# Self- and cross-attention layer with top-two expert routing and combination

A Trainium2 kernel in raw Bass, and a series of changes to it. Each change is traced through the code, then its result is given.

`attention` runs 32 batches in slots: slot i handles SELF scores of batch i and CROSS scores of batch i-1, while the other kind's last scored batch goes through its later stages. Each half of a slot has eight duos, and PE, ACT and DVE run matching `emit` loops, DVE counting heads as p from 0 to 15; the Pool engine pads and masks operands and makes some of the norm terms. PSUM holds two banks of scores (`ps_s`), two in `ps_e`, and four work banks (`ps_w`) that all side work shares in the fixed rotation of `uses` and `bank_of`. `take_bank` makes PE wait for the semaphore count of a bank's last reader, and explicit semaphores with counts per batch order everything else. `experts` and `combine` then process the routed rows through DRAM.

## The inputs

The reference program's inputs, by name, type and shape:

~~~text
x: float32 [32, 256, 256]
ctx_1024: float32 [32, 256, 256]
mask_Bx1x1xS2_ik0: int32 [32, 1, 1, 256]
L0_attn_wq: float32 [256, 256]
L0_attn_wk: float32 [256, 256]
L0_attn_wv: float32 [256, 256]
L0_xattn_Wq: float32 [256, 256]
L0_xattn_bq: float32 [256]
L0_xattn_Wk: float32 [256, 256]
L0_xattn_bk: float32 [256]
L0_xattn_Wv: float32 [256, 256]
L0_xattn_bv: float32 [256]
L0_xattn_Wo: float32 [256, 256]
L0_xattn_bo: float32 [256]
L0_ffn_router_w: float32 [256, 8]
L0_ffn_router_b: float32 [8]
L0_ffn_w1: float32 [8, 256, 1024]
L0_ffn_b1: float32 [8, 1024]
L0_ffn_w2: float32 [8, 1024, 256]
L0_ffn_b2: float32 [8, 256]
~~~

## The kernel

This version passes the check below. Parts that the changes do not touch are left out, as marked.

~~~python
from contextlib import ExitStack
import numpy as np
import concourse.bass as bass
from concourse import mybir
F32 = mybir.dt.float32
BF16 = mybir.dt.bfloat16
U32 = mybir.dt.uint32
I32 = mybir.dt.int32
ALU = mybir.AluOpType
ACT = mybir.ActivationFunctionType
AX = mybir.AxisListType
P = 128
D = 256
H = 16
R = D // H
S = 256
T2 = S // P
KD = D // P
STRIP = 32
MASK_ROW, MAX_ROW = R, R + 1
SCORE_ROWS, SHIFT_ROWS = R + 1, R + 2
SCALE = 1.0 / 4.0
MASK_VALUE = -1.0e9 / SCALE
EPS = 1e-5
HG = 4
GROUPS_OF_4 = H // HG
DUOS = H // 2
S_BANKS, W_BANKS = 2, 4
SELF, CROSS = 0, 1
Q, K = 0, 1
E = 8
F = 1024
TOP = 2
TILES = 32 * T2
TOKENS = 32 * S
CAP = -(-32 * S * 5 // (E * 4))
ROWS = E * CAP
SKIP = 4 * ROWS
CT = 5
CHUNK = CT * P
CHUNKS = ROWS // CHUNK
HALF = CHUNK // 2
FT = F // P
GT = 8
GROUPS = TILES // GT
SPARE = CAP // P
ROW = D + 2
def s_bank(T, p):
    return p % S_BANKS
def shifted_head(p):
    return p ^ 2
class Steps:
    def __init__(self, sem, per):
        self.sem, self.per = sem, per
    def count(self, b, k=None):
        return b * self.per + (self.per if k is None else k)
    def due(self, b, k=None):
        value = self.count(b, k)
        return not isinstance(value, int) or value > 0
class Drams:
    def __init__(self):
        self.slots = self.sums = None
    def make(self, nc):
        self.slots = nc.dram_tensor("slot_rows_dram", (ROWS, ROW), F32).ap()
        self.sums = nc.dram_tensor("sums_dram", (TOKENS + SPARE * P, D), F32).ap()
DRAMS = Drams()
class Tally:
    def __init__(self):
        self.n = 0
    def one(self):
        self.n += 1
        return self.n
def attention(nc, x_rows, x_cols, ctx_cols, mask_cols, w_self, w_cross, biases, tables, router, x2_out,
# ... lines 74 to 76 left out
    with ctx:
        def sb(name, shape, dt=F32):
            return ctx.enter_context(nc.sbuf_tensor(name, shape, dt))
        def steps(name, per):
            return Steps(ctx.enter_context(nc.semaphore(name)), per)
        def both(name, per_self, per_cross=None):
            return [steps(name + "_self", per_self), steps(name + "_cross", per_cross or per_self)]
# ... lines 84 to 156 left out
        ps_s = ctx.enter_context(nc.psum_tensor("ps_s", [P, S_BANKS, T2, S], F32))
        ps_e = ctx.enter_context(nc.psum_tensor("ps_e", [P, 2, T2, S], F32))
        ps_w = ctx.enter_context(nc.psum_tensor("ps_w", [P, W_BANKS, 512], F32))
# ... lines 160 to 178 left out
        slots_zero = ctx.enter_context(nc.semaphore("slots_zero"))
# ... lines 180 to 183 left out
        pad = both("pad", 2, 5)
        tr_mm = both("tr_mm", 4)
        tr_ev = both("tr_ev", 4)
        s_mm = both("s_mm", DUOS)
        s_max = both("s_max", H)
        neg_mm = both("neg_mm", 2)
        neg_ev = both("neg_ev", 2)
        e_mm = both("e_mm", DUOS)
        e_exp = both("e_exp", H)
        pv_mm = both("pv_mm", H // HG)
        pv_ev = both("pv_ev", H // HG)
        o_mm = both("o_mm", 2)
        ln = both("ln", 12, 11)
        ln_r = both("ln_r", 2)
        col_mm = both("col_mm", 1)
        col_ev = both("col_ev", 1)
        proj_mm = steps("proj_mm", 1)
        x1b_made = steps("x1b_made", 1)
        x2T_mm = steps("x2T_mm", 1)
        x2T_ev = steps("x2T_ev", 1)
        r_mm = steps("r_mm", 1)
        r_ev = steps("r_ev", 1)
        fences = {e: ctx.enter_context(nc.semaphore("fence_" + e)) for e in ("pool", "dve")}
        loop_first = 4
        def slots_of(emit, eng):
            def step(i):
                emit(i, SELF, CROSS, i, i - 2)
                emit(i, CROSS, SELF, i - 1, i)
            last_full = NB - 2
            for i in range(loop_first):
                step(i)
            with eng.Fori(loop_first, last_full + 1) as i:
                step(i)
            for i in range(last_full + 1, NB + 3):
                step(i)
        def there(b):
            return not isinstance(b, int) or 0 <= b < NB
        def before(T, b):
            other = b - 2 if T == SELF else b + 1
            return min(other, NB - 1) if isinstance(other, int) else other
        def by_head(a, t):
            return a[:, t, :].rearrange("p (m r) -> p m r", r=R)
        def max_columns(X, p):
            g, j = divmod(p, HG)
            return smax[X][:, :].rearrange("p (f j g t) -> p f j g t", f=2, j=HG, g=2)[:, g // 2, j:j + 2, g % 2, :]
        at = [dict(out_rows=1, x2_columns=3, project=(1, 1, 5, 5), values=(3, 3), columns=4, route=7,
                   stack_k=7, stack_q=7),
              dict(out_rows=1, project=(1, 1, 3, 3), columns=3, values=(5, 5), count=5, project_out=5,
                   stack_k=7, stack_q=7)]
        MAX1, STACK_K1, STACK_Q1, MAX0 = 1, 1, 1, 5
        uses = []
        for X, Y, oX, oY in ((SELF, CROSS, 0, -2), (CROSS, SELF, -1, 0)):
            a = at[X]
            for m in range(DUOS):
                if m == 0:
                    uses.append(("pv", X, 3, oX - 1))
                elif m % 2 == 0:
                    uses.append(("pv", Y, m // 2 - 1, oY))
                if m == a["out_rows"]:
                    uses += [("out_rows", X, 0, oX - 1), ("out_rows", X, 1, oX - 1)]
                if m == MAX1:
                    uses.append(("max_rows", Y, 1, oY))
                if m == STACK_K1:
                    uses.append(("stack_k", X, 1, oX))
                if m == STACK_Q1:
                    uses.append(("stack_q", X, 1, oX))
                if m == a.get("x2_columns"):
                    uses.append(("x2_columns", CROSS, 0, -3))
                for n in (0, 2):
                    if m == a["project"][n]:
                        uses.append(("project", Y, n // 2, oY + 1))
                if m == a["columns"]:
                    uses.append(("columns", X, 0, oX - 1))
                if m == a["values"][0]:
                    uses.append(("values", X, 0, oX))
                if m == a.get("project_out"):
                    uses.append(("project_out", CROSS, 0, oX - 1))
                if m == MAX0:
                    uses.append(("max_rows", X, 0, oX))
                if m == a.get("count"):
                    uses.append(("count", CROSS, 0, -3))
                if m == a["stack_k"]:
                    uses.append(("stack_k", Y, 0, oY + 1))
                if m == a["stack_q"]:
                    uses.append(("stack_q", Y, 0, oY + 1))
                if m == a.get("route"):
                    uses.append(("route", CROSS, 0, -3))
        bank_of = {use[:3]: n % W_BANKS for n, use in enumerate(uses)}
        def bank(name, T, k=0):
            return bank_of[name, T, k]
        def work(name, T, k=0):
            return ps_w[:, bank(name, T, k), :]
        def reader(name, T, b, k=0):
            return {
                "pv": (pv_ev[T], b, k + 1), "out_rows": (ln[T], b, 2 + 2 * k), "values": (v_ev[T], b, 1),
                "columns": (col_ev[T], b, 1), "project_out": (ln[CROSS], b, 5), "x2_columns": (x2T_ev, b, 1),
                "route": (r_ev, b, 1), "count": (count_ev, b, 2),
                "project": (qk_ev[T], b, (k + 1) * qk_ev[T].per // T2), "max_rows": (neg_ev[T], b, k + 1),
                "stack_k": (tr_ev[T], b, 2 * k + 1), "stack_q": (tr_ev[T], b, 2 * k + 2),
            }[name]
        def readers_after(i):
            return {bank(name, T, k): reader(name, T, i + o, k) for name, T, k, o in uses}
        block = ctx.enter_context(nc.Block())
        def load_src(sp, T, b):
            cols = (x_cols, ctx_cols)[T]
            if isinstance(b, int) and b == 0:
                a = cols[0:1]
            else:
                a = cols[bass.ds(b, 1)]
            sp.dma_start(src[T][:, :, :], a.rearrange("b (k p) s -> p (b k) s", p=P)).then_inc(src_in[T].sem, 16)
        def load_res(sp, b):
            a = x_rows[0:1] if isinstance(b, int) and b == 0 else x_rows[bass.ds(b, 1)]
            sp.dma_start(x_res[:, :, :], a.rearrange("b (t p) d -> p (b t) d", p=P)).then_inc(res_in.sem, 16)
# ... lines 297 to 332 left out
            def store_x2(b):
                sp.wait_ge(ln[CROSS].sem, ln[CROSS].count(b))
                if x2_sent.due(b - 1):
                    sp.wait_ge(x2_sent.sem, x2_sent.count(b - 1))
                sp.dma_start(DRAMS.sums[bass.ds(b * S, S), :].rearrange("(t p) d -> p t d", p=P),
                             x2[:, :, :]).then_inc(x2_sent.sem, 16)
# ... lines 339 to 364 left out
        def _(pe):
# ... lines 366 to 370 left out
            def take_bank(name, T, b, k=0):
                n = bank(name, T, k)
                if n in held:
                    steps_of, at_b, at_k = held[n]
                    pe.wait_ge(steps_of.sem, steps_of.count(at_b, at_k))
                held[n] = reader(name, T, b, k)
            def values(X, b, t):
                if t == 0:
                    pe.wait_ge(src_in[X].sem, src_in[X].count(b))
                    take_bank("values", X, b)
                for k in range(KD):
                    mm = nc.tensor.matmul(work("values", X)[:, t * D:(t + 1) * D], src[X][:, k, t * P:(t + 1) * P],
                                          wv[X][:, k, :], start=(k == 0), stop=(k == KD - 1))
                if t == T2 - 1:
                    mm.then_inc(v_mm[X].sem, 1)
            def project(Y, b, n):
                half, piece = divmod(n, 2)
                if piece == 0:
                    take_bank("project", Y, b, half)
                if n == 0:
                    pe.wait_ge(src_in[Y].sem, src_in[Y].count(b))
                out = work("project", Y, half)
                if Y == SELF:
                    mm = nc.tensor.matmul(out, src[SELF][:, piece, half * P:(half + 1) * P], wqk[SELF][:, piece, :],
# ... lines 395 to 405 left out
            def make_stack(name, Y, b, half):
                part = K if name == "stack_k" else Q
                if Y == CROSS and part == Q:
                    pe.wait_ge(qk_ev[CROSS].sem, qk_ev[CROSS].count(b))
# ... lines 410 to 419 left out
            def strip(h, rows):
                return slice(STRIP * (h % HG), STRIP * (h % HG) + rows)
# ... lines 422 to 462 left out
            def with_values(Y, b, g):
# ... lines 464 to 473 left out
                mm.then_inc(pv_mm[Y].sem, 1)
            def out_rows(X, b, t):
                pe.wait_ge(pv_ev[X].sem, pv_ev[X].count(b))
                take_bank("out_rows", X, b, t)
                for g in range(4):
                    mm = nc.tensor.transpose(work("out_rows", X, t)[:, g * P:(g + 1) * P], outT[X][:, g, t * P:(t + 1) * P], ident[:, :])
                mm.then_inc(o_mm[X].sem, 1)
            def columns(X, b):
                pe.wait_ge(ln[X].sem, ln[X].count(b, 12 if X == SELF else 4))
                take_bank("columns", X, b)
                rows = x1 if X == SELF else att2
                for k in range(KD):
                    for t in range(T2):
                        mm = nc.tensor.transpose(work("columns", X)[:, k * S + t * P:k * S + (t + 1) * P],
                                                 rows[:, t, k * P:(k + 1) * P], ident[:, :])
                mm.then_inc(col_mm[X].sem, 1)
            def project_out(b):
                pe.wait_ge(col_ev[CROSS].sem, col_ev[CROSS].count(b))
                take_bank("project_out", CROSS, b)
                for t in range(T2):
                    for k in range(KD):
                        mm = nc.tensor.matmul(work("project_out", CROSS)[:, t * D:(t + 1) * D],
                                              attT[:, k, t * P:(t + 1) * P], wo[:, k, :],
                                              start=(k == 0), stop=(k == KD - 1))
                mm.then_inc(proj_mm.sem, 1)
            def x2_columns(b):
                pe.wait_ge(ln[CROSS].sem, ln[CROSS].count(b))
                take_bank("x2_columns", CROSS, b)
                for k in range(KD):
                    for t in range(T2):
                        mm = nc.tensor.transpose(work("x2_columns", CROSS)[:, k * S + t * P:k * S + (t + 1) * P],
                                                 x2[:, t, k * P:(k + 1) * P], ident[:, :])
                mm.then_inc(x2T_mm.sem, 1)
            def route(b):
                pe.wait_ge(x2T_ev.sem, x2T_ev.count(b))
                take_bank("route", CROSS, b)
                for t in range(T2):
                    for k in range(KD):
                        mm = nc.tensor.matmul(work("route", CROSS)[:, t * 8:(t + 1) * 8], x2T[:, k, t * P:(t + 1) * P],
                                              rw[:, k, :], start=(k == 0), stop=(k == KD - 1))
                mm.then_inc(r_mm.sem, 1)
# ... lines 515 to 524 left out
            def max_rows(X, b, half):
                pe.wait_ge(s_max[X].sem, s_max[X].count(b, H // 2 * (half + 1)))
                take_bank("max_rows", X, b, half)
                nc.tensor.transpose(work("max_rows", X, half)[0:H, 0:P], smax[X][:, H * half:H * (half + 1)],
                                    ident[:, :]).then_inc(neg_mm[X].sem, 1)
            def emit(i, X, Y, bX, bY):
                if X == SELF and (not isinstance(i, int) or loop_first <= i < NB):
                    held.update(readers_after(i - 1))
                a = at[X]
                for m in range(DUOS):
                    duo(X, bX, Y, bY, m)
                    if m == 0 and there(bX - 1):
                        with_values(X, bX - 1, 3)
                    elif m > 0 and m % 2 == 0 and there(bY):
                        with_values(Y, bY, m // 2 - 1)
                    if there(bX - 1) and m == a["out_rows"]:
                        out_rows(X, bX - 1, 0)
                        out_rows(X, bX - 1, 1)
                    if there(bY) and m == MAX1:
                        max_rows(Y, bY, 1)
                    if there(bX) and m == STACK_K1:
                        make_stack("stack_k", X, bX, 1)
                    if there(bX) and m == STACK_Q1:
                        make_stack("stack_q", X, bX, 1)
                    if there(i - 3) and m == a.get("x2_columns"):
                        x2_columns(i - 3)
                    for n in range(4):
                        if there(bY + 1) and m == a["project"][n]:
                            project(Y, bY + 1, n)
                    if there(bX - 1) and m == a["columns"]:
                        columns(X, bX - 1)
                    for t in range(T2):
                        if there(bX) and m == a["values"][t]:
                            values(X, bX, t)
                    if there(bX - 1) and m == a.get("project_out"):
                        project_out(bX - 1)
                    if there(bX) and m == MAX0:
                        max_rows(X, bX, 0)
                    if there(i - 3) and m == a.get("count"):
                        count(i - 3)
                    if there(bY + 1) and m == a["stack_k"]:
                        make_stack("stack_k", Y, bY + 1, 0)
                    if there(bY + 1) and m == a["stack_q"]:
                        make_stack("stack_q", Y, bY + 1, 0)
                    if there(i - 3) and m == a.get("route"):
                        route(i - 3)
            for n in range(4):
                project(SELF, 0, n)
            make_stack("stack_k", SELF, 0, 0)
            make_stack("stack_q", SELF, 0, 0)
            slots_of(emit, pe)
        @block.scalar
        def _(act):
            def stack_columns(name, Y, b, half):
                part = K if name == "stack_k" else Q
                act.wait_ge(tr_mm[Y].sem, tr_mm[Y].count(b, 2 * half + (1 if part == K else 2)))
                if part == K and e_mm[Y].due(b - 1, 4 * half + 4):
# ... lines 582 to 598 left out
            def out_columns(Y, b, g):
                act.wait_ge(pv_mm[Y].sem, pv_mm[Y].count(b, g + 1))
                if g == 0:
                    if o_mm[Y].due(b - 1):
                        act.wait_ge(o_mm[Y].sem, o_mm[Y].count(b - 1))
                nc.scalar.copy(outT[Y][:, g, :], work("pv", Y, g)[:, 0:S]).then_inc(pv_ev[Y].sem, 1)
            def max_rows(X, b, half):
                act.wait_ge(neg_mm[X].sem, neg_mm[X].count(b, half + 1))
                if max_in[X].due(b - 1):
                    act.wait_ge(max_in[X].sem, max_in[X].count(b - 1))
                nc.scalar.copy(nrows[X][half][:, :], work("max_rows", X, half)[0:H, 0:P]).then_inc(neg_ev[X].sem, 1)
            def columns(X, b):
                act.wait_ge(col_mm[X].sem, col_mm[X].count(b))
                if X == SELF:
# ... lines 613 to 617 left out
                nc.scalar.copy((x1T if X == SELF else attT)[:, :, :],
                               work("columns", X).rearrange("p (k s) -> p k s", k=KD)).then_inc(col_ev[X].sem, 1)
            def x2_columns(b):
                act.wait_ge(x2T_mm.sem, x2T_mm.count(b))
                if r_mm.due(b - 1):
                    act.wait_ge(r_mm.sem, r_mm.count(b - 1))
                nc.scalar.copy(x2T[:, :, :], work("x2_columns", CROSS).rearrange("p (k s) -> p k s", k=KD)).then_inc(x2T_ev.sem, 1)
            def gates(b):
                act.wait_ge(top.sem, top.count(b))
                if chose.due(b - 1):
                    act.wait_ge(chose.sem, chose.count(b - 1))
                nc.scalar.activation(grown[:, :, :], below[:, :, :], ACT.Exp).then_inc(grew.sem, 1)
            def rows_to_send(b):
                act.wait_ge(ln[CROSS].sem, ln[CROSS].count(b))
                if gone.due(b - 1):
                    act.wait_ge(gone.sem, gone.count(b - 1))
                for c in range(TOP):
                    nc.scalar.copy(send[:, c, :, 0:D], x2[:, :, :]).then_inc(rows_sent.sem, 1)
            def emit(i, X, Y, bX, bY):
                a = at[X]
                for m in range(DUOS):
                    if there(bY):
# ... lines 640 to 642 left out
                    elif m > 0 and m % 2 == 0 and there(bY):
                        out_columns(Y, bY, m // 2 - 1)
                    if there(bY) and m == MAX1:
                        max_rows(Y, bY, 1)
                    if there(bX) and m == STACK_K1:
                        stack_columns("stack_k", X, bX, 1)
                    if there(bX) and m == STACK_Q1:
                        stack_columns("stack_q", X, bX, 1)
                    if there(i - 3) and m == a.get("x2_columns"):
                        x2_columns(i - 3)
                    if there(bX - 1) and m == a["columns"]:
                        columns(X, bX - 1)
                    if there(bX) and m == MAX0:
                        max_rows(X, bX, 0)
                    if there(i - 3) and X == SELF and m == 5:
                        rows_to_send(i - 3)
                    if there(i - 3) and X == CROSS and m == 1:
                        gates(i - 3)
                    if there(bY + 1) and m == a["stack_k"]:
                        stack_columns("stack_k", Y, bY + 1, 0)
                    if there(bY + 1) and m == a["stack_q"]:
                        stack_columns("stack_q", Y, bY + 1, 0)
            stack_columns("stack_k", SELF, 0, 0)
            stack_columns("stack_q", SELF, 0, 0)
            slots_of(emit, act)
        @block.vector
        def _(dve):
# ... lines 670 to 691 left out
            def maxima(X, b, p):
                dve.wait_ge(s_mm[X].sem, s_mm[X].count(b, p // 2 + 1))
                if p % (H // 2) == 0:
                    if neg_mm[X].due(b - 1, p // (H // 2) + 1):
                        dve.wait_ge(neg_mm[X].sem, neg_mm[X].count(b - 1, p // (H // 2) + 1))
                nc.vector.tensor_reduce(max_columns(X, p), ps_s[:, :, :, :], AX.X, ALU.max)\
                  .then_inc(s_max[X].sem, 2)
            def values(X, b):
                dve.wait_ge(v_mm[X].sem, v_mm[X].count(b))
                if pv_mm[X].due(b - 1):
                    dve.wait_ge(pv_mm[X].sem, pv_mm[X].count(b - 1))
                rows = work("values", X).rearrange("p (t h r) -> p t h r", t=T2, h=H)
                if X == SELF:
                    nc.vector.tensor_copy(val[X][:, :, :, 0:R], rows).then_inc(v_ev[X].sem, 1)
                else:
                    bias = bias_v[:, :].rearrange("p (h r) -> p h r", h=H).unsqueeze(1).to_broadcast([P, T2, H, R])
                    nc.vector.tensor_tensor(val[X][:, :, :, 0:R], rows, bias, ALU.add).then_inc(v_ev[X].sem, 1)
            def cross_part(b, half):
                part = (K, Q)[half]
                dve.wait_ge(qk_mm[CROSS].sem, qk_mm[CROSS].count(b, half + 1))
                rows = work("project", CROSS, half).rearrange("p (t h r) -> p t h r", t=T2, h=H)
                bias = bias_qk[:, part * D:(part + 1) * D].rearrange("p (h r) -> p h r", h=H).unsqueeze(1)\
                    .to_broadcast([P, T2, H, R])
                if part == K:
                    if pad[CROSS].due(b - 1):
                        dve.wait_ge(pad[CROSS].sem, pad[CROSS].count(b - 1))
                    out = keys[:, :, :].rearrange("p t (h r) -> p t h r", h=H)
                else:
                    if tr_mm[CROSS].due(b - 1):
                        dve.wait_ge(tr_mm[CROSS].sem, tr_mm[CROSS].count(b - 1))
                    out = padded[CROSS][:, :, Q, :, 0:R]
                nc.vector.tensor_tensor(out, rows, bias, ALU.add).then_inc(qk_ev[CROSS].sem, 1)
            def turn(b, t):
                dve.wait_ge(qk_mm[SELF].sem, qk_mm[SELF].count(b, t + 1))
                if pad[SELF].due(b - 1):
                    dve.wait_ge(pad[SELF].sem, pad[SELF].count(b - 1))
                pairs = work("project", SELF, t).rearrange("p (h c r) -> p h c r", c=2, r=R // 2)
                cos = rope_c[:, t, :].unsqueeze(1).to_broadcast([P, 2 * 2 * H, R // 2])
                sin = rope_s[:, t, :].unsqueeze(1).to_broadcast([P, 2 * H, R // 2])
                nc.vector.tensor_tensor(qk[:, t, :].rearrange("p (m r) -> p m r", r=R // 2),
                                        work("project", SELF, t).rearrange("p (m r) -> p m r", r=R // 2), cos, ALU.mult)\
                  .then_inc(qk_ev[SELF].sem, 1)
                turned = rot[:, t, :].rearrange("p (h c r) -> p h c r", c=2, r=R // 2)
                nc.vector.scalar_tensor_tensor(turned[:, :, 0, :], pairs[:, :, 1, :], -1.0, sin, ALU.mult, ALU.mult)\
                  .then_inc(qk_ev[SELF].sem, 1)
                nc.vector.tensor_tensor(turned[:, :, 1, :], pairs[:, :, 0, :], sin, ALU.mult).then_inc(qk_ev[SELF].sem, 1)
# ... lines 738 to 746 left out
            def normalise(X, b, rows, out):
                s = ln[X]
                dve.wait_ge(ln_r[X].sem, ln_r[X].count(b))
                for t in range(T2):
                    nc.vector.tensor_scalar(out[:, t, :], rows[:, t, :], mv[X][:, t, 0:1], rstd[X][:, t:t + 1],
                                            ALU.subtract, ALU.mult).then_inc(s.sem, 1)
            def divide(X, b, t):
                s, dst = ln[X], (att, att2)[X]
                dve.wait_ge(o_mm[X].sem, o_mm[X].count(b, t + 1))
                heads = work("out_rows", X, t).rearrange("p (h r) -> p h r", h=H)
                if t == 0:
                    if col_mm[X].due(b - 1):
                        dve.wait_ge(col_mm[X].sem, col_mm[X].count(b - 1))
                    if s.due(b - 1):
                        dve.wait_ge(s.sem, s.count(b - 1))
                    if ln[1 - X].due(before(X, b)):
                        dve.wait_ge(ln[1 - X].sem, ln[1 - X].count(before(X, b), 4))
                nc.vector.reciprocal(rden[:, t, :], heads[:, :, R]).then_inc(s.sem, 1)
                dve.wait_ge(s.sem, s.count(b, 2 * t + 1))
                nc.vector.tensor_tensor(dst[:, t, :].rearrange("p (h r) -> p h r", h=H), heads[:, :, 0:R],
                                        rden[:, t, :].unsqueeze(2).to_broadcast([P, H, R]), ALU.mult)\
                  .then_inc(s.sem, 1)
            def first_norm(b):
                dve.wait_ge(res_in.sem, res_in.count(b))
                dve.wait_ge(ln[SELF].sem, ln[SELF].count(b, 4))
                for t in range(T2):
                    nc.vector.tensor_tensor(y[:, t, :], att[:, t, :], x_res[:, t, :], ALU.add).then_inc(ln[SELF].sem, 1)
                mean_and_variance(SELF, b, 6, y, stats)
            def first_normed(b):
                if col_mm[SELF].due(b - 1):
                    dve.wait_ge(col_mm[SELF].sem, col_mm[SELF].count(b - 1))
                if x1b_made.due(b - 1):
                    dve.wait_ge(x1b_made.sem, x1b_made.count(b - 1))
                normalise(SELF, b, y, x1)
            def second_norm(b):
                dve.wait_ge(proj_mm.sem, proj_mm.count(b))
                dve.wait_ge(x1b_made.sem, x1b_made.count(b))
                nc.vector.tensor_tensor(y2[:, :, :].rearrange("p t d -> p (t d)"), work("project_out", CROSS),
                                        x1b[:, :, :].rearrange("p t d -> p (t d)"), ALU.add).then_inc(ln[CROSS].sem, 1)
                mean_and_variance(CROSS, b, 5, y2, stats2)
# ... lines 787 to 794 left out
            def routing_logits(b):
                dve.wait_ge(r_mm.sem, r_mm.count(b))
                if chose.due(b - 1):
                    dve.wait_ge(chose.sem, chose.count(b - 1))
                nc.vector.tensor_tensor(lg[:, :, :], work("route", CROSS)[:, 0:T2 * E].rearrange("p (t e) -> p t e", e=E),
                                        rb[:, :].unsqueeze(1).to_broadcast([P, T2, E]), ALU.add).then_inc(r_ev.sem, 1)
                dve.wait_ge(r_ev.sem, r_ev.count(b))
                dve.sem_inc(fences["dve"])
                for t in range(T2):
                    nc.vector.max(best[:, t, :], lg[:, t, :]).then_inc(top.sem, 1)
                dve.wait_ge(top.sem, top.count(b, 2))
                dve.sem_inc(fences["dve"])
                for t in range(T2):
                    nc.vector.max_index(which[:, t, :], best[:, t, :], lg[:, t, :]).then_inc(top.sem, 1)
                nc.vector.tensor_tensor(below[:, :, :], best[:, :, :], best[:, :, 0:1].to_broadcast([P, T2, E]),
                                        ALU.subtract).then_inc(top.sem, 1)
            def shares(b):
                dve.wait_ge(grew.sem, grew.count(b))
                if chose.due(b - 1):
                    dve.wait_ge(chose.sem, chose.count(b - 1))
                nc.vector.tensor_reduce(total[:, :], grown[:, :, :], AX.X, ALU.add).then_inc(shared.sem, 1)
                dve.wait_ge(shared.sem, shared.count(b, 1))
                nc.vector.reciprocal(share[:, :], total[:, :]).then_inc(shared.sem, 1)
            def choose(b):
                dve.wait_ge(shared.sem, shared.count(b))
                if slotted.due(b - 1):
                    dve.wait_ge(slotted.sem, slotted.count(b - 1))
                    dve.wait_ge(count_mm.sem, count_mm.count(b - 1))
                dve.wait_ge(top.sem, top.count(b))
                nc.vector.tensor_tensor(pick[:, :, :, :].rearrange("p c t e -> p t c e"),
                                        expert[:, :].unsqueeze(1).unsqueeze(1).to_broadcast([P, T2, TOP, E]),
                                        which[:, :, 0:TOP].unsqueeze(3).to_broadcast([P, T2, TOP, E]), ALU.is_equal)\
                  .then_inc(chose.sem, 1)
                nc.vector.tensor_tensor(gate[:, :, :], grown[:, :, 0:TOP].rearrange("p t c -> p c t"),
                                        share[:, :].unsqueeze(1).to_broadcast([P, TOP, T2]), ALU.mult)\
                  .then_inc(chose.sem, 1)
                dve.wait_ge(chose.sem, chose.count(b, 1))
                nc.vector.tensor_tensor(chosen[:, :, :], pick[:, 0, :, :], pick[:, 1, :, :], ALU.add)\
                  .then_inc(chose.sem, 1)
                nc.vector.tensor_scalar(base[:, :, :], which[:, :, 0:TOP].rearrange("p t c -> p c t"), float(CAP), None,
                                        ALU.mult).then_inc(chose.sem, 1)
            def positions(b):
                dve.wait_ge(count_mm.sem, count_mm.count(b))
                if slotted.due(b - 1):
                    dve.wait_ge(slotted.sem, slotted.count(b - 1))
                    dve.wait_ge(count_ev.sem, count_ev.count(b - 1))
                ps = work("count", CROSS)
                nc.vector.scalar_tensor_tensor(pos[:, :, :], ps[:, 0:T2 * E].rearrange("p (t e) -> p t e", e=E), -1.0,
                                               carry[:, :].unsqueeze(1).to_broadcast([P, T2, E]), ALU.add, ALU.add)\
                  .then_inc(count_ev.sem, 1)
                dve.wait_ge(count_ev.sem, count_ev.count(b, 1))
                nc.vector.tensor_tensor(carry[:, :], carry[:, :], ps[:, T2 * E:(T2 + 1) * E], ALU.add)\
                  .then_inc(count_ev.sem, 1)
            def own_positions(b):
                dve.wait_ge(slotted.sem, slotted.count(b, 1))
                nc.vector.tensor_reduce(own[:, :, :], at_pos[:, :, :, :], AX.X, ALU.add).then_inc(owned.sem, 1)
            def emit(i, X, Y, bX, bY):
                for p in range(H):
                    if there(bX) and p % 2 == 0:
                        maxima(X, bX, p)
                    if X == SELF:
                        if there(bX - 1) and p == 3:
                            divide(SELF, bX - 1, 0)
                            divide(SELF, bX - 1, 1)
                        if there(bX - 1) and p == 5:
                            first_norm(bX - 1)
                        if there(bX - 1) and p == 7:
                            first_normed(bX - 1)
                        if there(bY + 1) and p == 6:
                            cross_part(bY + 1, 0)
                        if there(bX) and p == 9:
                            values(SELF, bX)
                        if there(bY + 1) and p == 13:
                            cross_part(bY + 1, 1)
                    else:
                        if there(i - 3) and p == 1:
                            routing_logits(i - 3)
                        if there(bX - 1) and p == 3:
                            divide(CROSS, bX - 1, 0)
                            divide(CROSS, bX - 1, 1)
                        if there(bY + 1) and p == 5:
                            turn(bY + 1, 0)
                        if there(i - 3) and p == 6:
                            shares(i - 3)
                            choose(i - 3)
                        if there(bY + 1) and p == 8:
                            turn(bY + 1, 1)
                        if there(i - 3) and p == 12:
                            positions(i - 3)
                        if there(bX) and p == 11:
                            values(CROSS, bX)
                        if there(bX - 1) and p == 12:
                            second_norm(bX - 1)
                        if there(bX - 1) and p == 14:
                            second_normed(bX - 1)
                        if there(i - 3) and p == 15:
                            own_positions(i - 3)
            turn(0, 0)
            turn(0, 1)
            slots_of(emit, dve)
        @block.gpsimd
        def _(pool):
            def ready():
                pool.sem_inc(fences["pool"])
            def turned_parts(b):
                if tr_mm[SELF].due(b - 1):
                    pool.wait_ge(tr_mm[SELF].sem, tr_mm[SELF].count(b - 1))
                for t in range(T2):
                    pool.wait_ge(qk_ev[SELF].sem, qk_ev[SELF].count(b, 3 * (t + 1)))
                    ready()
                    nc.gpsimd.tensor_tensor(padded[SELF][:, t, :, :, 0:R].rearrange("p c h r -> p (c h) r"),
                                            by_head(qk, t), by_head(rot, t), ALU.add).then_inc(pad[SELF].sem, 1)
            def masked_keys(b):
                s = pad[CROSS]
                if tr_mm[CROSS].due(b - 1):
                    pool.wait_ge(tr_mm[CROSS].sem, tr_mm[CROSS].count(b - 1))
                ready()
                nc.gpsimd.tensor_copy(mask_now[:, :, :], mask_all[:, bass.ds(b, 1), :, :]
                                      .rearrange("p b t m -> p (b t) m")).then_inc(s.sem, 1)
                pool.wait_ge(s.sem, s.count(b, 1))
                ready()
                for t in range(T2):
                    nc.gpsimd.tensor_copy(padded[CROSS][:, t, K, :, MASK_ROW],
                                          mask_now[:, t, 1:2].to_broadcast([P, H])).then_inc(s.sem, 1)
                pool.wait_ge(qk_ev[CROSS].sem, qk_ev[CROSS].count(b, 1))
                ready()
                for t in range(T2):
                    nc.gpsimd.tensor_scalar(padded[CROSS][:, t, K, :, 0:R], by_head(keys, t), mask_now[:, t, 0:1],
                                            None, ALU.mult).then_inc(s.sem, 1)
            def inverse_deviation(X, b):
                pool.wait_ge(ln[X].sem, ln[X].count(b, 10 if X == SELF else 9))
                ready()
                nc.gpsimd.tensor_scalar(veps[X][:, :], mv[X][:, :, 1], EPS, None, ALU.add).then_inc(ln_r[X].sem, 1)
# ... lines 928 to 1023 left out
def routing(nc, logits, tables, slot_s, slot_g, weight):
    return
# ... lines 1026 to 1034 left out
    def __init__(self, sems, per):
        self.sems, self.per = sems, per
    def count(self, q, parity):
        return q * (self.per // 2) + (self.per - parity * (self.per // 2))
    def due(self, q):
        return not isinstance(q, int) or q >= 0
def dispatch(nc, x2_dram, slots, slot_s):
    return
def experts(nc, slots, results, ident_dram, w1, b1, w2, b2):
    per_expert = CAP // CHUNK
    with ExitStack() as ctx:
        def sb(name, shape, dt=F32):
            return ctx.enter_context(nc.sbuf_tensor(name, shape, dt))
        def sem(name):
            return ctx.enter_context(nc.semaphore(name))
# ... lines 1050 to 1060 left out
        ps_t = ctx.enter_context(nc.psum_tensor("m_ps_t", [P, 2, 512], F32))
        ps_h = ctx.enter_context(nc.psum_tensor("m_ps_h", [P, 4, 512], F32))
        ps_o = ctx.enter_context(nc.psum_tensor("m_ps_o", [P, 2, 512], F32))
# ... lines 1064 to 1078 left out
            def four(i):
                for u in range(4):
                    emit(i * 4 + u, i * 2 + u // per_expert, u % 2, u // per_expert)
# ... lines 1082 to 1165 left out
            def emit(q, e, u, pe_):
                hidden(q, u, pe_, e)
                if not isinstance(q, int) or q + 1 < CHUNKS:
                    to_columns(q + 1, 1 - u)
                output(q, pe_)
# ... lines 1171 to 1187 left out
        def _(dve):
            def columns(q, u):
                for c in range(CT):
                    dve.wait_ge(t_mm.sem, t_mm.count(q, c + 1))
# ... lines 1192 to 1201 left out
            def emit(q, e, u, pe_):
                if not isinstance(q, int) or q + 1 < CHUNKS:
                    columns(q + 1, 1 - u)
                if u == 0:
                    dve.wait_ge(w_in.sems[pe_], w_in.count(e, pe_))
# ... lines 1207 to 1216 left out
def combine(nc, x2_dram, results, slot_g, weight, out):
    with ExitStack() as ctx:
        def sb(name, shape, dt=F32):
            return ctx.enter_context(nc.sbuf_tensor(name, shape, dt))
        def sem(name):
            return ctx.enter_context(nc.semaphore(name))
# ... lines 1223 to 1239 left out
            def load(q, u):
                if normed.due(q - 2):
                    sp.wait_ge(normed.sem, normed.count(q - 2))
                sp.dma_start(rows[:, u, :, :], DRAMS.sums[bass.ds(q * (GT * P), GT * P), :]
                             .rearrange("(g p) d -> p g d", p=P)).then_inc(come.sems[u], 16)
# ... lines 1245 to 1247 left out
            def store(q, u):
                act.wait_ge(normed.sem, normed.count(q))
                if sent.due(q - 2):
                    act.wait_ge(sent.sems[u], sent.count(q - 2, u))
                act.dma_start(out_rows[bass.ds(q * (GT * P), GT * P), :].rearrange("(g p) d -> p g d", p=P),
                              done[:, u, :, :]).then_inc(sent.sems[u], 16)
# ... lines 1254 to 1287 left out
def rope_tables():
    inverse = (1.0 / 10000.0 ** (np.arange(0, R, 2, dtype=np.float32) / np.float32(R))).astype(np.float32)
    angle = np.outer(np.arange(S, dtype=np.float32), inverse).astype(np.float32)
    return np.cos(angle), np.sin(angle)
def program(nc, a, out):
    NB = 32
    x2_dram = nc.dram_tensor("x2_dram", (NB, S, D), F32).ap()
    slots = nc.dram_tensor("slots_dram", (ROWS, D), F32).ap()
    results = nc.dram_tensor("results_dram", (ROWS, D), F32).ap()
    x2_rows = x2_dram.rearrange("b s d -> (b s) d")
    with ExitStack() as ctx:
        slot_s = ctx.enter_context(nc.sbuf_tensor("slot_s", [P, TOP, TILES], U32))
        slot_g = ctx.enter_context(nc.sbuf_tensor("slot_g", [P, TOP, TILES], U32))
        weight = ctx.enter_context(nc.sbuf_tensor("weight", [P, TOP, TILES], F32))
        logits = ctx.enter_context(nc.sbuf_tensor("logits", [P, NB, T2, E], F32))
# ... lines 1303 to 1311 left out
def kernel(**inputs):
    from concourse import bacc
    from concourse.bass_utils import run_bass_kernel_spmd
    def array(name):
        return np.asarray(inputs[name])
    def halves(w):
        return w.reshape(H, R // 2, 2, D).transpose(0, 2, 1, 3).reshape(D, D)
# ... lines 1319 to 1349 left out
    for name, value in arrays.items():
        value = np.ascontiguousarray(value)
        given[f"in_{name}"] = value
        a[name] = nc.dram_tensor(f"in_{name}", value.shape, mybir.dt.from_np(value.dtype), kind="ExternalInput").ap()
    out = nc.dram_tensor("out_0", (32, S, D), F32, kind="ExternalOutput").ap()
# ... lines 1355 to 1358 left out
~~~

## The check

Each version is built for the chip and then run in the instruction-level simulator with its race detector on. The run must end, and the outputs must be finite and agree with the reference within bounds. A version can fail by a data race (a PSUM bank conflict among them), a semaphore race, a deadlock, NaN or inf, wrong values, a read of memory that it has not written, or a refusal by the build. The simulator fills memory that was never written with NaN and refuses most reads of bytes that still belong to an earlier tile.

## Change 1, to the kernel above

~~~diff
--- before.py
+++ after.py
@@ -226,11 +226,11 @@
         def max_columns(X, p):
             g, j = divmod(p, HG)
             return smax[X][:, :].rearrange("p (f j g t) -> p f j g t", f=2, j=HG, g=2)[:, g // 2, j:j + 2, g % 2, :]
-        at = [dict(out_rows=1, x2_columns=3, project=(1, 1, 5, 5), values=(3, 3), columns=4, route=7,
+        at = [dict(out_rows=1, x2_columns=5, project=(1, 2, 5, 6), values=(3, 3), columns=4, route=7,
                    stack_k=7, stack_q=7),
-              dict(out_rows=1, project=(1, 1, 3, 3), columns=3, values=(5, 5), count=5, project_out=5,
-                   stack_k=7, stack_q=7)]
-        MAX1, STACK_K1, STACK_Q1, MAX0 = 1, 1, 1, 5
+              dict(out_rows=1, project=(1, 2, 3, 3), columns=3, values=(4, 5), count=4, project_out=5,
+                   stack_k=6, stack_q=7)]
+        MAX1, STACK_K1, STACK_Q1, MAX0 = 0, 0, 1, 4
         uses = []
         for X, Y, oX, oY in ((SELF, CROSS, 0, -2), (CROSS, SELF, -1, 0)):
             a = at[X]
@@ -853,9 +853,8 @@
                     if there(bX) and p % 2 == 0:
                         maxima(X, bX, p)
                     if X == SELF:
-                        if there(bX - 1) and p == 3:
-                            divide(SELF, bX - 1, 0)
-                            divide(SELF, bX - 1, 1)
+                        if there(bX - 1) and p in (3, 4):
+                            divide(SELF, bX - 1, p - 3)
                         if there(bX - 1) and p == 5:
                             first_norm(bX - 1)
                         if there(bX - 1) and p == 7:
@@ -879,7 +878,7 @@
                             choose(i - 3)
                         if there(bY + 1) and p == 8:
                             turn(bY + 1, 1)
-                        if there(i - 3) and p == 12:
+                        if there(i - 3) and p == 10:
                             positions(i - 3)
                         if there(bX) and p == 11:
                             values(CROSS, bX)
~~~

The change renumbers the duos at which PE and ACT do their side work, which reorders `uses` and so `bank_of`, splits the SELF `divide` over p 3 and 4, and runs `positions` at p 10. Two things are to be checked: whether no bank is retaken between two pieces of one `project` or `values`, and whether PE can reach every duo that `divide(SELF, bX - 1, 1)` follows before needing its `ln[SELF]` count.

`take_bank` runs only for piece 0 of a half and for `t == 0` of `values`. CROSS `project` 0 is use 6, bank 2, at duos 1 and 2; only use 7, bank 3, lies between. CROSS `project` 1 is use 13, bank 1, at duos 5 and 6; use 14, bank 2, lies between. SELF `project` 0 is use 24, bank 0, followed by use 25, bank 1. CROSS `values` is use 29, bank 1; uses 30 and 31 take banks 2 and 3. SELF `project` 1 and SELF `values` issue both parts at duo 3. So no foreign first matmul, which clears a whole bank's written bits on the 32-partition quadrants it writes (the Trainium skill, "PSUM — Partial Sum Buffer"), comes between two pieces in their bank.

`divide(SELF, bX - 1, 1)` follows `maxima` at p 4, which waits for `s_mm` 3, duo 2. SELF `out_rows` 1 is use 4, bank 0, retaken by use 8 at duo 3, and `duo(X, bX, Y, bY, m)` opens each m. `out_rows` 0, bank 3, is retaken inside duo 2 and needs only count 2, raised at p 3. PE reaches duo 2 first. `positions` at p 10 follows `maxima` of duo 5, and PE issues `count`, at duo 4, before that duo.

Verdict: it passes the check.

Result: the version passed the check.

## Change 2, on top of change 1

~~~diff
--- before.py
+++ after.py
@@ -863,14 +863,13 @@
                             cross_part(bY + 1, 0)
                         if there(bX) and p == 9:
                             values(SELF, bX)
-                        if there(bY + 1) and p == 13:
+                        if there(bY + 1) and p == 14:
                             cross_part(bY + 1, 1)
                     else:
                         if there(i - 3) and p == 1:
                             routing_logits(i - 3)
-                        if there(bX - 1) and p == 3:
-                            divide(CROSS, bX - 1, 0)
-                            divide(CROSS, bX - 1, 1)
+                        if there(bX - 1) and p in (3, 4):
+                            divide(CROSS, bX - 1, p - 3)
                         if there(bY + 1) and p == 5:
                             turn(bY + 1, 0)
                         if there(i - 3) and p == 6:
~~~

On DVE, the second `cross_part` moves from p 13 to p 14, and the two CROSS `divide` calls are issued at p 3 and p 4. Two things are to be checked: whether PE issues the last score duo before any wait on the `qk_ev[CROSS]` count from that `cross_part`, and whether the bank of CROSS `out_rows` 1 is retaken only after the duo that `maxima` at p 4 awaits.

`cross_part(bY + 1, 1)` now follows `maxima` at p 14, which waits for `s_mm[SELF]` 8, the last duo. On PE, `duo(X, bX, Y, bY, m)` opens m 7, and `stack_k` and `stack_q` of that CROSS batch come after it in the same m; the printed wait on `qk_ev[CROSS].count(b)` is in `make_stack`. CROSS `project` 1 is use 13, bank 1, retaken by use 17, `route`, also later in m 7. Its own matmuls stand at duos 5 and 6. The last score duo therefore precedes each of these waits, and DVE gets through p 14 to raise the count.

CROSS `out_rows` 1 is use 22, bank 2. Uses 23, 24 and 25 take banks 3, 0 and 1; use 26, SELF `project` 1, retakes bank 2 at duo 3 and needs `ln[CROSS]` 4. `maxima` at p 4 waits for `s_mm[CROSS]` 3, duo 2, already issued by then. `columns` asks for the same 4, also at duo 3. `out_rows` 0, bank 1, is retaken in duo 2 after its scores, needing the 2 raised at p 3. Each retake follows the awaited duo.

Verdict: it passes the check.

Result: the version passed the check.

## Change 3, to the kernel above

~~~diff
--- before.py
+++ after.py
@@ -226,7 +226,7 @@
         def max_columns(X, p):
             g, j = divmod(p, HG)
             return smax[X][:, :].rearrange("p (f j g t) -> p f j g t", f=2, j=HG, g=2)[:, g // 2, j:j + 2, g % 2, :]
-        at = [dict(out_rows=1, x2_columns=3, project=(1, 1, 5, 5), values=(3, 3), columns=4, route=7,
+        at = [dict(out_rows=1, x2_columns=3, project=(1, 1, 5, 5), values=(3, 3), columns=5, route=7,
                    stack_k=7, stack_q=7),
               dict(out_rows=1, project=(1, 1, 3, 3), columns=3, values=(5, 5), count=5, project_out=5,
                    stack_k=7, stack_q=7)]
~~~

The change moves SELF `columns` from duo 4 to duo 5 on PE and ACT, which also exchanges the places of `columns` and the second CROSS `project` in `uses`. Two things are to be checked: whether each bank renumbered in `bank_of` is released by its reader before `take_bank` needs it, and whether `x1T` of a batch is filled before PE reaches the work that depends on it.

Uses 11 and 12 become CROSS `project` 1, bank 3, and SELF `columns`, bank 0. In a full slot bank 3 was held by use 7, `pv` CROSS 0, and bank 0 by use 8, `x2_columns`; ACT releases them at duos 2 and 3. Uses 15 and 16 retake them at duo 7. The rotation itself closes no circle.

ACT's `columns(SELF, b)` waits for `col_mm[SELF]`, fills `x1T` and raises `col_ev[SELF]`. The second half of CROSS `project` makes Q (`part = (K, Q)[half]`), and cross-attention takes its queries from the self-attention output, whose columns are `x1T`. In slot 1, `bX - 1` and `bY + 1` are both 0, so both calls concern batch 0.

With both at duo 5, `emit` reaches `project(CROSS, 0, 2)` before `columns(SELF, 0)`. PE's read of `x1T` there, not printed, has to wait for `col_ev[SELF]` 1, still 0. ACT waits for `col_mm[SELF]` 1, which the later `columns` transposes would raise. Matmuls start in program order (the Trainium skill, "TensorE: Matmul & The Clock Gate"), so PE never reaches them: a deadlock.

Verdict: it deadlocks.

Result: the version deadlocked.

~~~text
DeadlockException: Deadlock detected!
simulate(): machine quiescent with 22 timeline(s) still parked — deadlock:
  Core 0: ACT waits for PE, PE waits for ACT.
  The program has branches, so an instruction said to be still to come may never run.
  Core 0: ACT is stuck at I-3007 (TensorCopy, kernel.py:618): col_mm_self (Sem158) is 0 and must be >= 1. PE I-605 (Matmult, kernel.py:487) would add 1, but comes 8 instructions after I-596, where PE is stuck; 5 more instructions would add to it.
  Core 0: PE is stuck at I-596 (Matmult, kernel.py:401): col_ev_self (Sem160) is 0 and must be >= 1. ACT I-3007 (TensorCopy, kernel.py:618) would add 1, but ACT is stuck at it; 5 more instructions would add to it.
[cut]
~~~

## Change 4, on top of change 1

~~~diff
--- before.py
+++ after.py
@@ -853,8 +853,9 @@
                     if there(bX) and p % 2 == 0:
                         maxima(X, bX, p)
                     if X == SELF:
-                        if there(bX - 1) and p in (3, 4):
-                            divide(SELF, bX - 1, p - 3)
+                        if there(bX - 1) and p == 3:
+                            divide(SELF, bX - 1, 0)
+                            divide(SELF, bX - 1, 1)
                         if there(bX - 1) and p == 5:
                             first_norm(bX - 1)
                         if there(bX - 1) and p == 7:
@@ -878,7 +879,7 @@
                             choose(i - 3)
                         if there(bY + 1) and p == 8:
                             turn(bY + 1, 1)
-                        if there(i - 3) and p == 10:
+                        if there(i - 3) and p == 12:
                             positions(i - 3)
                         if there(bX) and p == 11:
                             values(CROSS, bX)
~~~

The change puts both SELF `divide` calls back at p 3 and `positions` back at p 12 on DVE, and keeps the renumbered duo table. Two things are to be checked: whether `positions` can raise `count_ev` before PE must retake the `count` bank, and whether both SELF `out_rows` transposes reach `o_mm[SELF]` without PE first needing DVE work placed after p 3.

`count` is use 31, bank 3, at CROSS duo 4; bank 3 is next taken by use 35, SELF `stack_q` 0, at duo 7, against `(count_ev, b, 2)`. `positions` follows `maxima` at p 12, which waits for `s_mm[CROSS]` 7, duo 6. Up to that duo PE's bank waits are on earlier work: use 32 retakes bank 0 from `pv` SELF 1, read by ACT. After duo 6, use 33 retakes bank 1 from CROSS `values`, read at p 11, and use 34 retakes bank 2 from `max_rows`, read by ACT. Both `count_ev` increments can thus come while PE still has duo 7 ahead of the retake.

SELF `out_rows` 0 and 1 are uses 3 and 4 at duo 1, banks 3 and 0. Their holders are `stack_q` SELF 0 and `pv` SELF 3, both read by ACT. Use 0 retook bank 0 from `project_out`, whose `ln[CROSS]` 5 comes from `second_norm` at p 12 of the preceding half. `maxima` at p 0 and p 2 await only duos 0 and 1. So `o_mm[SELF]` gains 2 in duo 1, and both divisions at p 3 can run.

Verdict: it passes the check.

Result: the version passed the check.

## Change 5, to the kernel above

~~~diff
--- before.py
+++ after.py
@@ -869,9 +869,8 @@
                     else:
                         if there(i - 3) and p == 1:
                             routing_logits(i - 3)
-                        if there(bX - 1) and p == 3:
-                            divide(CROSS, bX - 1, 0)
-                            divide(CROSS, bX - 1, 1)
+                        if there(bX - 1) and p in (3, 4):
+                            divide(CROSS, bX - 1, p - 3)
                         if there(bY + 1) and p == 5:
                             turn(bY + 1, 0)
                         if there(i - 3) and p == 6:
~~~

The change issues the two CROSS `divide` calls at p 3 and p 4, with a `maxima` between them, instead of both at p 3. Two things are to be checked: whether `rden` and the `ln[CROSS]` counts stay ordered across the two calls, and whether PE can issue the duo that `maxima` at p 4 awaits before `take_bank` needs the second call's `ln[CROSS]` count.

`divide` writes `rden[:, t, :]` and `dst[:, t, :]` of its own t, and waits for `s.count(b, 2 * t + 1)` before its multiply. The increments still come as 1, 2, 3, 4, and the `t == 0` waits stay at p 3. The `maxima` between the calls writes `smax` and raises only `s_max`. Data and counts keep their order.

CROSS `out_rows` 1 is use 20, bank 0. SELF `project` 0 is use 24, bank 0, and also stands at duo 1, so `take_bank` there needs `ln[CROSS]` count 4 of the batch.

In slot 2 the CROSS half has `bX` 1 and divides batch 0. The call at p 3 brings `ln[CROSS]` to 2. At p 4 `maxima` waits for `s_mm[CROSS]` 8 + 3 = 11, while duos 0 and 1 give 10. Duo 2 would add the eleventh, but PE is still in duo 1, waiting for `ln[CROSS]` 4. VectorE is strict FIFO and matmuls start in program order (the Trainium skill, "PSUM — Partial Sum Buffer"), so the second `divide` cannot pass `maxima`. PE and DVE wait on each other.

Verdict: it deadlocks.

Result: the version deadlocked.

~~~text
DeadlockException: Deadlock detected!
simulate(): machine quiescent with 5 timeline(s) still parked — deadlock:
  Core 0: PE waits for DVE, DVE waits for PE.
  The program has branches, so an instruction said to be still to come may never run.
  Core 0: PE is stuck at I-1043 (EventSemaphore, just before kernel.py:394): ln_cross (Sem155) is 2 and must be >= 4. DVE I-4036 (Reciprocal, kernel.py:764) would add 1, but comes 2 instructions after I-4033, where DVE is stuck; 63 more instructions would add to it.
  Core 0: DVE is stuck at I-4033 (EventSemaphore, just before kernel.py:697): s_mm_cross (Sem137) is 10 and must be >= 11. PE I-1053 (Matmult, kernel.py:449) would add 1, but comes 9 instructions after I-1043, where PE is stuck; 37 more instructions would add to it.
[cut]
~~~

## Change 6, on top of change 2

~~~diff
--- before.py
+++ after.py
@@ -226,11 +226,11 @@
         def max_columns(X, p):
             g, j = divmod(p, HG)
             return smax[X][:, :].rearrange("p (f j g t) -> p f j g t", f=2, j=HG, g=2)[:, g // 2, j:j + 2, g % 2, :]
-        at = [dict(out_rows=1, x2_columns=5, project=(1, 2, 5, 6), values=(3, 3), columns=4, route=7,
+        at = [dict(out_rows=1, x2_columns=3, project=(1, 1, 5, 5), values=(3, 3), columns=5, route=7,
                    stack_k=7, stack_q=7),
-              dict(out_rows=1, project=(1, 2, 3, 3), columns=3, values=(4, 5), count=4, project_out=5,
-                   stack_k=6, stack_q=7)]
-        MAX1, STACK_K1, STACK_Q1, MAX0 = 0, 0, 1, 4
+              dict(out_rows=1, project=(1, 1, 3, 3), columns=3, values=(5, 5), count=5, project_out=5,
+                   stack_k=7, stack_q=7)]
+        MAX1, STACK_K1, STACK_Q1, MAX0 = 1, 1, 1, 5
         uses = []
         for X, Y, oX, oY in ((SELF, CROSS, 0, -2), (CROSS, SELF, -1, 0)):
             a = at[X]
~~~

The change restores the original duo table and `MAX1` to `MAX0` constants, except that SELF `columns` stands at duo 5, and leaves the DVE placements as they are. Two things are to be checked: whether the banks of `out_rows` 1 are retaken only after the duo that `maxima` at p 4 awaits, and whether `x1T` of a batch is filled before PE reaches the work that depends on it.

`uses` again places SELF `out_rows` 1 as use 2, bank 2, and CROSS `project` 0 as use 6, bank 2, both at duo 1. `take_bank` for the latter needs `ln[SELF]` 4. DVE keeps `divide(SELF, bX - 1, p - 3)` at p 3 and p 4, and `maxima` at p 4 waits for duo 2. The retake precedes the awaited duo.

In slot 1, `bX` is 1. The first division of batch 0 brings `ln[SELF]` to 2. DVE then waits for `s_mm[SELF]` 8 + 3 = 11, having 10 from duos 0 and 1. PE cannot issue duo 2, because it waits in duo 1 for `ln[SELF]` 4; the second division that would raise it stands behind `maxima`. The circle is closed.

SELF `columns` at duo 5 follows `project(CROSS, b, 2)` in `emit`, though the CROSS queries come from `x1T`, which ACT fills only after `columns`. That is a second fault, four duos later in slot 1. The CROSS `out_rows` 1 bank, 0, is likewise retaken by use 24 at duo 1, first in slot 2. PE stops before both.

Verdict: it deadlocks.

Result: the version deadlocked.

~~~text
DeadlockException: Deadlock detected!
simulate(): machine quiescent with 6 timeline(s) still parked — deadlock:
  Core 0: PE waits for DVE, DVE waits for PE.
  The program has branches, so an instruction said to be still to come may never run.
  Core 0: PE is stuck at I-562 (EventSemaphore, just before kernel.py:401): ln_self (Sem154) is 2 and must be >= 4. DVE I-3907 (Reciprocal, kernel.py:764) would add 1, but comes 2 instructions after I-3904, where DVE is stuck; 69 more instructions would add to it.
  Core 0: DVE is stuck at I-3904 (EventSemaphore, just before kernel.py:697): s_mm_self (Sem136) is 10 and must be >= 11. PE I-571 (Matmult, kernel.py:449) would add 1, but comes 8 instructions after I-562, where PE is stuck; 37 more instructions would add to it.
[cut]
~~~
